# A change to a kernel

A Trainium2 kernel in raw Bass. Each change is traced through the code before it is run; then its result is given, and at the end why.

## The inputs

From the reference program:

~~~python
kernel_name = 'mk_vit_tower_d1_tok_img768_r4_a660a4'
~~~

The reference program's inputs, by name, type and shape:

~~~text
x: float32 [64, 3, 96, 96]
L0_tok_W: float32 [768, 192]
L0_attn_W_attn: float32 [576, 192]
L0_attn_b_attn: float32 [576]
L0_attn_W_o: float32 [192, 192]
L0_attn_b_o: float32 [192]
L0_ffn_router_w: float32 [8, 192]
L0_ffn_w1: float32 [8, 192, 768]
L0_ffn_b1: float32 [8, 768]
L0_ffn_w2: float32 [8, 768, 192]
L0_ffn_b2: float32 [8, 192]
~~~

## The kernel

This version passes the check below. Parts that the changes do not touch are left out, as marked.

~~~python
from contextlib import ExitStack
import numpy as np
import concourse.bass as bass
from concourse import mybir
F32 = mybir.dt.float32
F16 = mybir.dt.float16
BF16 = mybir.dt.bfloat16
U32 = mybir.dt.uint32
ALU = mybir.AluOpType
ACT = mybir.ActivationFunctionType
AX = mybir.AxisListType
B, CIN, IMG, PATCH = 64, 3, 96, 16
SIDE = IMG // PATCH
T = SIDE * SIDE
C, HEADS = 192, 12
HD = C // HEADS
E, F = 8, 768
DTOK = CIN * PATCH * PATCH
KT = DTOK // 128
TI = 3
TT = TI * T
NT = -(-B // TI)
HC = C // 2
HCP = 112
HH = HEADS // 2
GH = 3
NG = HEADS // GH
KEYS = GH * T
GC = GH * HD
VC = GC + GH
FC = F // 128
LAST = B * T - (NT - 1) * TT
TOPK = 2
ST_ = 128
NS = TOPK * B * T // ST_ + E - 1
ROW = C + 4
TOKEN, FIRST, GAP, SECOND = range(C, ROW)
SPARE = NS * ST_
S_X, S_W = 2.0 ** 8, 2.0 ** 10
S_XW = S_X * S_W
S_Q, S_V, S_P, S_G = 2.0 ** 6, 2.0 ** 8, 2.0 ** 12, 2.0 ** 6
EPS = 1e-5
PRODUCTS = [(0, 0), (0, 1), (1, 0)]
LAST_COLUMN = 2 * 127
LOADED = 8
CR = 2
def DONE(t):
    return t + 1 + CR
def FREE2(t):
    return t + 1
def FREE1(t):
    return t + CR
def build(nc, xt, wtok, wqkv, wo, wr, w1, w2, idf, idh, selq, causal, selv, hmask, vmask, vones, eid,
          before, tileno, tokens, real, empty, slots, yrows, out):
    ds = bass.ds
    ctx = ExitStack()
    with ctx:
        def sb(name, shape, dt=F32):
            return ctx.enter_context(nc.sbuf_tensor(name, shape, dt))
        def sem(name):
            return ctx.enter_context(nc.semaphore(name))
        H = sb("H", [TT, NT * C])
        XN = sb("XN", [HC + 1, NT * 4 * TT], F16)
        W1 = [sb(f"W1{p}", [HC + 1, E * 2 * F], F16) for p in "hl"]
        W2E = FC * C + C
        W2 = [sb(f"W2{p}", [128, E * W2E], F16) for p in "hl"]
        ST = sb("ST", [TT, NT * 6])
        MEAN = sb("MEAN", [TT, NT])
        VAR = sb("VAR", [TT, NT])
        DM = sb("DM", [TT, NT])
        SCALE = sb("SCALE", [128, 1])
        RS = sb("RS", [TT, NT])
        EPSV = sb("EPSV", [TT, 1])
        ONE = sb("ONE", [1, 128], F16)
        IDF = sb("IDF", [128, 128])
        IDH = sb("IDH", [128, 128], F16)
        SELQ = sb("SELQ", [T, TT], BF16)
        CAUS = sb("CAUS", [T, T], BF16)
        SELV = sb("SELV", [TT, TI * KEYS], F16)
        HM = sb("HM", [HC, HH * TT], F16)
        VM = sb("VM", [KEYS, C])
        VO = sb("VO", [KEYS, GH], F16)
        EID = sb("EID", [TT, E])
        WA = [sb(f"WA{p}", [HC + 1, 2 * 3 * C], F16) for p in "hl"]
        WO = [sb(f"WO{p}", [HC + 1, 2 * C], F16) for p in "hl"]
        WR = [sb(f"WR{p}", [HC, 2 * E], F16) for p in "hl"]
        WSTG = sb("WSTG", [128, 2 * F])
        REG = sb("REG", [128, max(6 * KT * TT, NT * ROW)])
        XW = KT * TT
        XHL = REG[:, 4 * XW:6 * XW].bitcast(F16)
        Y = [REG[0:TT, p * NT * C // 2:(p + 1) * NT * C // 2].bitcast(F16) for p in range(2)]
        RB = REG[0:TT, 0:NT * ROW]
        RBH = RB.bitcast(F16)
        KW = 2 * HH * TT
        KBR = sb("KBR", [128, 2 * KW])
        KB = [KBR[0:HC, p * KW:(p + 1) * KW].bitcast(F16) for p in range(2)]
        WT = [KBR[:, p * KT * C // 2:(p + 1) * KT * C // 2].bitcast(F16) for p in range(2)]
        cut = [0]
        def after(cols):
            cut[0] += cols
            return KBR[:, cut[0] - cols:cut[0]]
        XR = [after(C) for _ in range(2)]
        XM = [after(ROW - C) for _ in range(2)]
        YO = [after(C) for _ in range(2)]
        IDX = [after(1).bitcast(U32) for _ in range(2)]
        MATCH = [after(1) for _ in range(2)]
        GATE = [after(1) for _ in range(2)]
        BEFORE = after(64).bitcast(F16)[0:TT]
        ONES = after(64).bitcast(F16)[0:TT]
        TILENO, TOKENS, REAL = after(NS), after(NT)[0:TT], after(1)[0:TT]
        EXPF, EXPI = after(NS), after(NS).bitcast(mybir.dt.int32)
        PASSED = after(NS * (E - 1))
        CNTI = after(E).bitcast(mybir.dt.int32)
        CUM = [after(2 * E) for _ in range(2)]
        START = after(E)
        JUNK, JUNK2 = after(1), after(1)[0:1]
        DW = TI * (TT + T)
        PTR = sb("PTR", [128, 2 * NG * DW])
        PT = [PTR[0:KEYS, p * NG * DW:(p + 1) * NG * DW].bitcast(F16) for p in range(2)]
        SMALL = [(wtok, WT, 128, KT * C), (wqkv, WA, HC + 1, 6 * C), (wo, WO, HC + 1, 2 * C), (wr, WR, HC, 2 * E)]
        RAW, LANDED, at = [], [], 0
# ... lines 122 to 125 left out
        G = PTR[:, 0:2 * F]
        GP = [PTR[:, (2 + p) * F:(3 + p) * F].bitcast(F16) for p in range(2)]
        BATCHES, at = [], 0
# ... lines 129 to 133 left out
        XF = sb("XF", [TT, 2 * C])
        XP = sb("XP", [TT, 2 * 2 * C], F16)
        QM = [sb(f"QM{p}", [HC, 2 * 2 * DW], F16) for p in "hl"]
        KP = [sb(f"KP{p}", [HC, 2 * 2 * TT], F16) for p in "hl"]
        VP = [sb(f"VP{p}", [TT, 2 * C], F16) for p in "hl"]
        VB = [sb(f"VB{p}", [KEYS, 2 * TI * NG * VC], F16) for p in "hl"]
        LG = VB[0][:, 0:2 * NT * E].bitcast(F32)
        MX = sb("MX", [TT, 2 * HEADS])
        PR = sb("PR", [TT, 2 * HEADS * T])
        RD = sb("RD", [TT, 2 * HEADS])
        YF = sb("YF", [TT, 2 * C])
        YT = sb("YT", [HC + 1, 2 * 4 * ST_], F16)
        M8 = PR[:, 0:NT * E]
        I8 = PR[:, NT * E:2 * NT * E].bitcast(U32)
        OH = [WSTG[0:TT, n * NT * E:(n + 1) * NT * E] for n in range(2)]
        OWN = [WSTG[0:TT, (2 + n) * NT * E:(3 + n) * NT * E] for n in range(2)]
        SLOTS = WSTG[0:TT, 4 * NT * E:5 * NT * E]
        CHOSEN = WSTG[0:TT, 5 * NT * E:5 * NT * E + NT * E // 2].bitcast(F16)
        RT = PR[:, 2 * NT * E:2 * NT * E + 8 * NT]
        SLOTI = PR[:, 2 * NT * E + 8 * NT:2 * NT * E + 10 * NT].bitcast(U32)
        PSA = ctx.enter_context(nc.psum_tensor("PSA", [128, 8 * 512], F32))
        def bank(n, rows, cols, dt=F32):
            v = PSA[0:rows, n * 512:(n + 1) * 512]
            return (v.bitcast(dt) if dt != F32 else v)[:, 0:cols]
        const_in, consts_set = sem("const_in"), sem("consts_set")
        raw_in = [sem(f"raw_in{n}") for n in range(4)]
# ... lines 160 to 182 left out
        rank_mm, count, dispatched = sem("rank_mm"), sem("count"), sem("dispatched")
        rows_in = [sem(f"rows_in{n}") for n in range(2)]
        meta_in = [sem(f"meta_in{n}") for n in range(2)]
        match_done, gate_done, xr_mm, xt_done = sem("match_done"), sem("gate_done"), sem("xr_mm"), sem("xt_done")
        up_mm, gelu_done, gh_done, gl_done, down_mm, y_done = [sem(n) for n in ("up_mm", "gelu_done", "gh_done", "gl_done", "down_mm", "y_done")]
# ... lines 188 to 190 left out
        CONSTS = [(IDF, idf), (IDH, idh), (SELQ, selq), (CAUS, causal), (SELV, selv), (HM, hmask), (VM, vmask), (VO, vones), (EID, eid)]
        LATER = [(BEFORE, before), (TILENO, tileno), (TOKENS, tokens), (REAL, real)]
        ROUTED = 15
        FILLS = 12
        block = ctx.enter_context(nc.Block())
        def xs(slot, k):
            return REG[:, (2 * slot + k) * XW:(2 * slot + k + 1) * XW]
        def xhl(u, p):
            return XHL[:, (2 * u + p) * XW:(2 * u + p + 1) * XW]
        def htile(t):
            return H[:, ds(t * C, C)]
        def xn(t, p, c):
            return XN[:, ds(t * (4 * TT) + (2 * p + c) * TT, TT)]
        def diag(buf, u, n):
            return buf[:, u * n * DW:(u + 1) * n * DW].rearrange("p (b q) -> p b q", q=TT + T)[:, :, 0:T]
        def kbd(p, u):
            return KB[p][:, u * KW:(u + 1) * KW]
        def vbd(p, u):
            return VB[p][:, u * TI * NG * VC:(u + 1) * TI * NG * VC]
        def heads(ap):
            return ap.rearrange("p (h k) -> p h k", h=HEADS)
        def row_part(N, t, u, at, cols):
            return XP[:, u * 2 * C + at:u * 2 * C + at + cols] if N is N1 else RBH[:, ds(t * (2 * ROW) + at, cols)]
        PIECES = 2 * E
        N1_STEPS = (NT - 2) // 4
        W1_STEPS = PIECES // 2 - N1_STEPS
        W2_STEPS = (NT - 4) // 2 - W1_STEPS
        OP_STEPS = PIECES // 2 - W2_STEPS
        def w1_piece(work, i, u):
            at = (i * 2 + u) * F
            work(i * 2 + u, u, W1, at, WSTG[0:HC + 1, u * F:(u + 1) * F])
        def w2_piece(work, i, u):
            at = (i * 2 + u) * (W2E // 2)
            work(i * 2 + (u + PIECES), u, W2, at, WSTG[:, u * F:u * F + W2E // 2])
        @block.sync
        def _(sp):
            def patches(pair, slot):
                sp.dma_start(REG[:, slot * 2 * XW:(slot + 1) * 2 * XW].rearrange("p (t c) -> p t c", t=2),
                             xt[ds(pair * 2, 2), :, :].rearrange("t p c -> p t c")).then_inc(x_in[slot], 16)
            sp.dma_start(LANDED[0], wtok).then_inc(raw_in[0], 16)
            patches(0, 0)
            patches(1, 1)
            LOOPED = (NT // 2 - 3) // 2
            with sp.Fori(0, LOOPED) as i:
                for slot in range(2):
                    sp.wait_ge(xl_done, i * 4 + (2 * slot + 2 + CR))
                    patches(i * 2 + (2 + slot), slot)
            for n in range(1, len(SMALL)):
                sp.dma_start(LANDED[n], SMALL[n][0]).then_inc(raw_in[n], 16)
            for dst, src in CONSTS:
                sp.dma_start(dst[:, :], src).then_inc(const_in, 16)
            for pair in range(2 + 2 * LOOPED, NT // 2):
                sp.wait_ge(xl_done, 2 * (pair - 1) + CR)
                patches(pair, pair % 2)
            with sp.Fori(0, PIECES // 2) as i:
                for u in range(2):
                    sp.wait_ge(w_lo, i * 2 + (u + 1))
                    sp.dma_start(WSTG[0:HCP, u * F:(u + 1) * F], w1[:, ds((i * 2 + u) * F, F)]).then_inc(w_in[u], 16)
            with sp.Fori(0, PIECES // 2) as i:
                for u in range(2):
                    sp.wait_ge(w_lo, i * 2 + (PIECES + u + 1))
                    sp.dma_start(WSTG[:, u * F:u * F + W2E // 2], w2[:, ds((i * 2 + u) * (W2E // 2), W2E // 2)]).then_inc(w_in[u], 16)
            sp.dma_start(slots.rearrange("(p n) c -> p (n c)", p=ST_), empty.rearrange("(p n) c -> p (n c)", p=ST_)).then_inc(empty_in, 16)
            sp.wait_ge(s_mm, DONE(NT - 1))
            for dst, src in LATER:
                sp.dma_start(dst, src).then_inc(later_in, 16)
            sp.wait_ge(dispatched, 16 * TOPK * NT)
            sp.wait_ge(empty_in, 16)
            def load_rows(s, u, free):
                at = ds(s * ST_, ST_)
                if free:
                    sp.wait_ge(xr_mm, FREE2(s))
                sp.dma_start(XR[u], slots[at, 0:C]).then_inc(rows_in[u], 16)
                if free:
                    sp.wait_ge(gate_done, FREE2(s))
                sp.dma_start(XM[u], slots[at, C:ROW]).then_inc(meta_in[u], 16)
            load_rows(0, 0, False)
            load_rows(1, 1, False)
            with sp.Fori(0, (NS - 3) // 2) as i:
                for u in range(2):
                    load_rows(i * 2 + (2 + u), u, True)
            load_rows(NS - 1, 0, True)
            for u in range(2):
                sp.wait_ge(y_stored[u], 16 * ((NS + 1 - u) // 2))
            for n, (t, tiles, home) in enumerate(BATCHES):
                rows = yrows[t * TT * TOPK:min((t + tiles) * TT, B * T) * TOPK, :].rearrange("(t p k) c -> p t (k c)", t=tiles, k=TOPK)
                sp.dma_start(home.rearrange("p (t c) -> p t c", t=tiles), rows).then_inc(parts_in[n], 16)
            for n, (t, tiles, home) in enumerate(BATCHES):
                sp.wait_ge(summed, 2 * n + 2)
                sp.dma_start(out[t * TT:min((t + tiles) * TT, B * T), :].rearrange("(t p) c -> p t c", t=tiles),
                             H[0:home.shape[0], t * C:(t + tiles) * C].rearrange("p (t c) -> p t c", c=C)).then_inc(out_stored, 16)
            sp.wait_ge(out_stored, 16 * len(BATCHES))
        @block.gpsimd
        def _(gp):
            for s in (kbl_done, yl_done):
                gp.sem_inc(s, CR)
            fills = [(EPSV[:, :], EPS / S_X ** 2), (ONE[:, :], S_G), (SCALE[:, :], S_W), (XN[HC:HC + 1, :], 0.0),
                     (XN[HC:HC + 1, :].rearrange("p (t c) -> p t c", t=NT)[:, :, 0:2 * TT], S_X),
                     (YT[HC:HC + 1, :], 0.0), (YT[HC:HC + 1, :].rearrange("p (t c) -> p t c", t=2)[:, :, 0:2 * ST_], S_X)]
            fills += [(buf[p][:, :], 0.0) for buf in (QM, VB) for p in range(2)]
            for n, (dst, value) in enumerate(fills):
                if n:
                    gp.wait_ge(consts_set, n)
                nc.gpsimd.memset(dst, value).then_inc(consts_set, 1)
            gp.wait_ge(consts_set, len(fills))
            gp.wait_ge(const_in, 16 * len(CONSTS))
            nc.gpsimd.tensor_copy(VB[0][:, :].rearrange("p (n c) -> p n c", c=VC)[:, :, GC:VC],
                                  VO[:, :].unsqueeze(1).to_broadcast([KEYS, 2 * TI * NG, GH])).then_inc(consts_set, 1)
            gp.wait_ge(consts_set, FILLS)
            gp.wait_ge(small_lo, len(SMALL))
            nc.gpsimd.memset(PTR[:, :], 0.0).then_inc(pt_zero, 1)
            gp.sem_inc(w_lo, 2)
            def piece_low(n, u, to, at, raw):
                gp.wait_ge(w_hi, n + 1)
                nc.gpsimd.tensor_tensor(to[1][0:raw.shape[0], ds(at, raw.shape[1])], raw,
                                        to[0][0:raw.shape[0], ds(at, raw.shape[1])], ALU.subtract).then_inc(w_lo, 1)
            def keys_low(t, u):
                gp.wait_ge(kl_done, DONE(t))
                gp.wait_ge(s_mm, FREE2(t))
                nc.gpsimd.tensor_tensor(
                    kbd(1, u).rearrange("p (c h k) -> p c h k", c=2, h=HH),
                    KP[1][:, u * 2 * TT:(u + 1) * 2 * TT].rearrange("p (c k) -> p c k", c=2).unsqueeze(2).to_broadcast([HC, 2, HH, TT]),
                    HM[:, :].rearrange("p (h k) -> p h k", h=HH).unsqueeze(1).to_broadcast([HC, 2, HH, TT]),
                    ALU.mult).then_inc(kbl_done, 1)
            def y_low(t, u):
                gp.wait_ge(yh_done, t + 1)
                nc.gpsimd.tensor_tensor(Y[1][:, ds(t * C, C)], YF[:, u * C:(u + 1) * C], Y[0][:, ds(t * C, C)], ALU.subtract).then_inc(yl_done, 1)
            with gp.Fori(0, N1_STEPS) as i:
                for u in range(2):
                    w1_piece(piece_low, i, u)
            keys_low(0, 0)
            keys_low(1, 1)
            keys_low(2, 0)
            with gp.Fori(0, W1_STEPS) as i:
                for u in range(2):
                    t = i * 2 + (1 + u)
                    y_low(t - 1, u)
                    keys_low(t + 2, 1 - u)
                    w1_piece(piece_low, i + N1_STEPS, u)
            with gp.Fori(0, W2_STEPS) as i:
                for u in range(2):
                    t = i * 2 + (2 * W1_STEPS + 1 + u)
# ... lines 333 to 339 left out
            y_low(NT - 1, 1)
            with gp.Fori(0, OP_STEPS) as i:
                for u in range(2):
                    w2_piece(piece_low, i + W2_STEPS, u)
# ... lines 344 to 351 left out
            for t in range(NT):
                n = TT if t < NT - 1 else LAST
                for k in range(TOPK):
                    gp.indirect_dma_start(out=slots, out_offset=bass.IndirectOffsetOnAxis(ap=SLOTI[0:n, k * NT + t:k * NT + t + 1], axis=0),
                                          in_=RB[0:n, t * ROW:(t + 1) * ROW], in_offset=None).then_inc(dispatched, 16)
            def store_rows(s, u, first=False):
                if not first:
                    gp.wait_ge(store_turn, s)
                gp.wait_ge(y_done, DONE(s))
                nc.gpsimd.tensor_tensor(JUNK[0:1, :], CUM[0][0:1, 0:1], CUM[0][0:1, 0:1], ALU.add).then_inc(store_turn, 1)
                gp.indirect_dma_start(out=yrows, out_offset=bass.IndirectOffsetOnAxis(ap=IDX[u], axis=0),
                                      in_=YO[u], in_offset=None).then_inc(y_stored[u], 16)
            store_rows(0, 0, True)
            with gp.Fori(0, (NS - 1) // 2) as i:
                for v in (1, 2):
                    store_rows(i * 2 + v, v % 2)
        @block.scalar
        def _(act):
            for s in (xh_done, h_done, N1[1], N1[4], qh_done, kh_done, vh_done, p_done, pth_done, yt_done, N2[1], N2[4], gelu_done, gh_done):
                act.sem_inc(s, CR)
            def small_hi_part(n):
                act.wait_ge(raw_in[n], 16)
                nc.scalar.activation(SMALL[n][1][0][:, :], RAW[n], ACT.Copy, scale=S_W).then_inc(small_hi, 1)
            small_hi_part(0)
            def patch_hi(t, u, slot, k, landed):
                act.wait_ge(x_in[slot], landed)
                act.wait_ge(emb_mm, FREE2(t))
                nc.scalar.activation(xhl(u, 0), xs(slot, k), ACT.Copy, scale=S_X).then_inc(xh_done, 1)
            def h_out(t, u):
                act.wait_ge(emb_mm, DONE(t))
                nc.scalar.activation(htile(t), bank(u, TT, C), ACT.Copy, scale=1 / S_XW).then_inc(h_done, 1)
            patch_hi(0, 0, 0, 0, 16)
            with act.Fori(0, (NT - 2) // 4) as i:
                for v in range(4):
                    t, ahead = i * 4 + v, v + 1
                    patch_hi(t + 1, ahead % 2, ahead // 2 % 2, ahead % 2, i * 16 + (16 if ahead < 4 else 32))
                    h_out(t, v % 2)
            patch_hi(NT - 1, 1, 0, 1, 16 * (NT // 4 + 1))
# ... lines 390 to 393 left out
            def deviation(mv, done):
                act.wait_ge(mv, 6)
                nc.scalar.activation(RS[:, :], VAR[:, :], ACT.Sqrt, bias=EPSV[:, 0:1], scale=1 / (C * S_X ** 2)).then_inc(done, 1)
            def norm_hi(N, t, u):
                act.wait_ge(N[0], DONE(t))
                act.wait_ge(N[3], FREE2(t))
                nc.scalar.activation(row_part(N, t, u, 0, C), XF[:, u * C:(u + 1) * C], ACT.Copy).then_inc(N[1], 1)
            def norm_out(N, t, u):
                act.wait_ge(N[3], DONE(t))
                if N is N1:
                    nc.scalar.activation(XN[0:HC, ds(t * (4 * TT), 4 * TT)], bank(2 + u, HC, 4 * TT, F16), ACT.Copy).then_inc(N[4], 1)
                else:
                    act.wait_ge(r_mm, FREE2(t))
                    nc.scalar.activation(YT[0:HC, u * 4 * ST_:(u + 1) * 4 * ST_].rearrange("p (n q) -> p n q", q=ST_)[:, :, 0:TT],
                                         bank(2 + u, HC, 4 * TT, F16).rearrange("p (n q) -> p n q", q=TT), ACT.Copy).then_inc(N[4], 1)
            def piece_hi(n, u, to, at, raw):
                act.wait_ge(w_in[u], (n - u) * 8 + 16)
                nc.scalar.activation(raw, raw, ACT.Copy, scale=S_W).then_inc(w_scaled, 1)
                act.wait_ge(w_scaled, n + 1)
                nc.scalar.activation(to[0][0:raw.shape[0], ds(at, raw.shape[1])], raw, ACT.Copy).then_inc(w_hi, 1)
            def norm(N, pieces):
                norm_hi(N, 0, 0)
                with act.Fori(0, N1_STEPS) as i:
                    for v in range(4):
                        norm_hi(N, i * 4 + (v + 1), (v + 1) % 2)
                        norm_out(N, i * 4 + v, v % 2)
                        if pieces and v % 2:
                            w1_piece(piece_hi, i, v // 2)
                norm_hi(N, NT - 1, 1)
                norm_out(N, NT - 2, 0)
                norm_out(N, NT - 1, 1)
            act.wait_ge(consts_set, 1)
            deviation(mv_done, sd_done)
            norm(N1, True)
            def qkv_hi(t, u):
                act.wait_ge(qk_mm, DONE(t))
# ... lines 430 to 440 left out
            def exps(t, u):
                act.wait_ge(sub_done, DONE(t))
                pr = PR[:, u * HEADS * T:(u + 1) * HEADS * T]
                nc.scalar.activation(pr, pr, ACT.Exp, scale=HD ** -0.5 / S_Q ** 2).then_inc(p_done, 1)
            def y_hi(t, u):
                act.wait_ge(yf_done, DONE(t))
                nc.scalar.activation(Y[0][:, ds(t * C, C)], YF[:, u * C:(u + 1) * C], ACT.Copy).then_inc(yh_done, 1)
            def probs_hi(t, u):
                act.wait_ge(pt_mm, DONE(t))
                act.wait_ge(o_mm, FREE2(t))
                nc.scalar.activation(diag(PT[0], u, NG), bank(3, KEYS, NG * TT).rearrange("p (b q) -> p b q", q=T), ACT.Copy,
                                     scale=S_P).then_inc(pth_done, 1)
# ... lines 453 to 458 left out
            probs_hi(0, 0)
            with act.Fori(0, W1_STEPS) as i:
                for u in range(2):
                    t = i * 2 + (1 + u)
# ... lines 463 to 466 left out
                    w1_piece(piece_hi, i + N1_STEPS, u)
            with act.Fori(0, W2_STEPS) as i:
                for u in range(2):
                    t = i * 2 + (2 * W1_STEPS + 1 + u)
# ... lines 471 to 485 left out
            def y_out(t, u):
                    act.wait_ge(yt_mm, DONE(t))
                    act.wait_ge(op_mm, FREE2(t))
                    nc.scalar.activation(YT[0:HC, u * 4 * ST_:(u + 1) * 4 * ST_].rearrange("p (n q) -> p n q", q=ST_)[:, :, 0:TT],
                                         bank(u, HC, 4 * TT, F16).rearrange("p (n q) -> p n q", q=TT), ACT.Copy).then_inc(yt_done, 1)
            with act.Fori(0, OP_STEPS) as i:
                for v in range(4):
                    y_out(i * 4 + v, v % 2)
                    if v % 2:
                        w2_piece(piece_hi, i + W2_STEPS, v // 2)
            with act.Fori(0, (NT - 4 * OP_STEPS) // 4) as i:
                for v in range(4):
                    y_out(i * 4 + (4 * OP_STEPS + v), v % 2)
            for t in range(NT // 4 * 4, NT):
                y_out(t, t % 2)
            deviation(mv2_done, sd2_done)
            norm(N2, False)
            act.wait_ge(route, 3)
            nc.scalar.activation(RT[:, NT:2 * NT], RT[:, 0:NT], ACT.Exp, scale=1 / S_XW).then_inc(gap_exp, 1)
            nc.scalar.activation(JUNK2, EPSV[0:1, :], ACT.Gelu).then_inc(gap_exp, 1)
            def hidden(s, u):
                g = G[:, u * F:(u + 1) * F]
                act.wait_ge(up_mm, DONE(s))
                act.wait_ge(gl_done, FREE2(s))
                nc.scalar.activation(g.rearrange("p (h c) -> p h c", h=2),
                                     PSA[:, 2 * u * 512:(2 * u + 2) * 512].rearrange("p (h c) -> p h c", h=2)[:, :, 0:F // 2],
                                     ACT.Gelu, scale=1 / S_XW).then_inc(gelu_done, 1)
                act.wait_ge(gelu_done, DONE(s))
                act.wait_ge(down_mm, FREE2(s))
                nc.scalar.activation(GP[0][:, u * F:(u + 1) * F], g, ACT.Copy, scale=S_G).then_inc(gh_done, 1)
# ... lines 516 to 520 left out
        def _(dve):
# ... lines 522 to 524 left out
            def low(dst, src, scale, hi):
                return nc.vector.scalar_tensor_tensor(dst, src, scale, hi, ALU.mult, ALU.subtract)
            def small_lo_part(n):
                dve.wait_ge(small_hi, n + 1)
                low(SMALL[n][1][1][:, :], RAW[n], S_W, SMALL[n][1][0][:, :]).then_inc(small_lo, 1)
            small_lo_part(0)
            def patch_lo(t, u, slot, k):
                dve.wait_ge(xh_done, DONE(t))
                low(xhl(u, 1), xs(slot, k), S_X, xhl(u, 0)).then_inc(xl_done, 1)
            def stats(t, st):
                nc.vector.bn_stats(ST[:, ds(t * 6, 6)], htile(t)).then_inc(st, 1)
            def variances(st, mv):
                s = ST[:, :].rearrange("p (t c) -> p t c", c=6)
                dve.wait_ge(st, DONE(NT - 1))
                nc.vector.tensor_tensor(MEAN[:, :], s[:, :, 1], s[:, :, 4], ALU.add).then_inc(mv, 1)
                nc.vector.tensor_tensor(DM[:, :], s[:, :, 1], s[:, :, 4], ALU.subtract).then_inc(mv, 1)
                nc.vector.tensor_tensor(VAR[:, :], s[:, :, 2], s[:, :, 5], ALU.add).then_inc(mv, 1)
                dve.wait_ge(mv, 3)
                nc.vector.tensor_scalar(MEAN[:, :], MEAN[:, :], 0.5, None, ALU.mult).then_inc(mv, 1)
                nc.vector.scalar_tensor_tensor(DM[:, :], DM[:, :], 0.25 * C, DM[:, :], ALU.mult, ALU.mult).then_inc(mv, 1)
                dve.wait_ge(mv, 5)
                nc.vector.tensor_tensor(VAR[:, :], VAR[:, :], DM[:, :], ALU.add).then_inc(mv, 1)
# ... lines 547 to 560 left out
            def norm_row(N, t, u):
                dve.wait_ge(N[2], FREE2(t))
                nc.vector.tensor_scalar(XF[:, u * C:(u + 1) * C], htile(t), MEAN[:, ds(t, 1)], RS[:, ds(t, 1)],
                                        ALU.subtract, ALU.mult).then_inc(N[0], 1)
            def norm_lo(N, t, u):
                dve.wait_ge(N[1], DONE(t))
                nc.vector.tensor_tensor(row_part(N, t, u, C, C), XF[:, u * C:(u + 1) * C],
                                        row_part(N, t, u, 0, C), ALU.subtract).then_inc(N[2], 1)
            def norm(N, sd, rs):
                dve.wait_ge(sd, 1)
                nc.vector.reciprocal(RS[:, :], RS[:, :]).then_inc(rs, 1)
                dve.wait_ge(rs, 1)
                norm_row(N, 0, 0)
            norm(N1, sd_done, rs_done)
            with dve.Fori(0, (NT - 2) // 4) as i:
                for v in range(4):
                    norm_row(N1, i * 4 + (v + 1), (v + 1) % 2)
# ... lines 578 to 596 left out
            def shift(t, u):
                dve.wait_ge(s_mm, DONE(t))
                dve.wait_ge(sub_done, FREE2(t))
                mx = MX[:, u * HEADS:(u + 1) * HEADS]
                nc.vector.tensor_reduce(mx, heads(bank(2, TT, HEADS * T)), AX.X, ALU.max).then_inc(mx_done, 1)
                dve.wait_ge(mx_done, DONE(t))
                dve.wait_ge(pt_mm, FREE2(t))
                nc.vector.tensor_tensor(heads(PR[:, u * HEADS * T:(u + 1) * HEADS * T]), heads(bank(2, TT, HEADS * T)),
                                        mx.unsqueeze(2).to_broadcast([TT, HEADS, T]), ALU.subtract).then_inc(sub_done, 1)
            def values(t, u):
                dve.wait_ge(vr_mm, DONE(t))
                dve.wait_ge(o_mm, FREE2(t))
                for p, done in ((0, vbh_done), (1, vbl_done)):
                    nc.vector.tensor_tensor(
                        vbd(p, u).rearrange("p (b g c) -> p b g c", b=TI, g=NG)[:, :, :, 0:GC],
                        PSA[0:KEYS, 4 * 512:7 * 512].rearrange("p (b c) -> p b c", b=TI)[:, :, p * C:(p + 1) * C].rearrange("p b (g c) -> p b g c", g=NG),
                        VM[:, :].rearrange("p (g c) -> p g c", g=NG).unsqueeze(1).to_broadcast([KEYS, TI, NG, GC]),
                        ALU.mult).then_inc(done, 1)
            def probs_lo(t, u):
                dve.wait_ge(pth_done, DONE(t))
                low(diag(PT[1], u, NG), bank(3, KEYS, NG * TT).rearrange("p (b q) -> p b q", q=T), S_P, diag(PT[0], u, NG)).then_inc(ptl_done, 1)
            def outputs(t, u):
                dve.wait_ge(o_mm, DONE(t))
                o = bank(7, TT, NG * VC).rearrange("p (g c) -> p g c", g=NG)
                rd = RD[:, u * HEADS:(u + 1) * HEADS].rearrange("p (g h) -> p g h", g=NG)
                dve.wait_ge(yf_done, FREE2(t))
                nc.vector.reciprocal(rd, o[:, :, GC:VC]).then_inc(rd_done, 1)
                dve.wait_ge(rd_done, DONE(t))
                dve.wait_ge(yl_done, FREE2(t))
                nc.vector.tensor_tensor(
                    YF[:, u * C:(u + 1) * C].rearrange("p (g h d) -> p g h d", g=NG, h=GH),
                    o[:, :, 0:GC].rearrange("p g (h d) -> p g h d", h=GH),
                    rd.unsqueeze(3).to_broadcast([TT, NG, GH, HD]), ALU.mult).then_inc(yf_done, 1)
# ... lines 630 to 636 left out
            probs_lo(0, 0)
            with dve.Fori(0, (NT - 4) // 2) as i:
                for u in range(2):
                    t = i * 2 + (1 + u)
# ... lines 641 to 659 left out
            def residual(t, u):
                dve.wait_ge(op_mm, DONE(t))
                nc.vector.scalar_tensor_tensor(htile(t), bank(2 + u, TT, C), 1 / S_XW, htile(t), ALU.mult, ALU.add).then_inc(h2_done, 1)
            residual(0, 0)
            with dve.Fori(0, (NT - 2) // 4) as i:
                for v in range(4):
                    t = i * 4 + (1 + v)
# ... lines 667 to 676 left out
            def logits(t, u):
                dve.wait_ge(r_mm, DONE(t))
                nc.vector.tensor_copy(LG[:, ds(t * E, E)], bank(4 + u, TT, E)).then_inc(lg_done, 1)
            norm_row(N2, 1, 1)
            norm_lo(N2, 0, 0)
            norm_row(N2, 2, 0)
            norm_lo(N2, 1, 1)
            with dve.Fori(0, (NT - 4) // 6) as i:
                for v in range(6):
                    t = i * 6 + (2 + v)
# ... lines 687 to 715 left out
            def routed(n):
                dve.wait_ge(route, n)
# ... lines 718 to 722 left out
            last = CHOSEN[:, (NT - 1) * E:NT * E]
            nc.vector.tensor_scalar(last, last, REAL[:, 0:1], None, ALU.mult).then_inc(route, 1)
            carry = RB.rearrange("p (t c) -> p t c", c=ROW)
            dve.wait_ge(gap_exp, 1)
            nc.vector.tensor_scalar(col[4], col[1], 1.0, S_G * S_W, ALU.add, ALU.mult).then_inc(route, 1)
# ... lines 728 to 737 left out
            dve.wait_ge(ones_set, 3)
            nc.vector.tensor_scalar(CNTI, bank(7, ST_, E), float(ST_ - 1), None, ALU.add).then_inc(count, 1)
            dve.wait_ge(count, 1)
            nc.vector.tensor_scalar(CNTI, CNTI, 7, None, ALU.logical_shift_right).then_inc(count, 1)
            dve.wait_ge(count, 2)
            nc.vector.tensor_copy(CUM[0][:, E:2 * E], CNTI).then_inc(count, 1)
# ... lines 744 to 748 left out
            cum = CUM[1]
            nc.vector.tensor_scalar(START, cum[:, E - 1:2 * E - 1], float(ST_), None, ALU.mult).then_inc(count, 1)
            passed = PASSED.rearrange("p (s e) -> p s e", e=E - 1)
            nc.vector.tensor_tensor(passed, TILENO.unsqueeze(2).to_broadcast([ST_, NS, E - 1]),
                                    cum[:, E:2 * E - 1].unsqueeze(1).to_broadcast([ST_, NS, E - 1]), ALU.is_ge).then_inc(count, 1)
            dve.wait_ge(count, 7)
            nc.vector.tensor_tensor(SLOTS.rearrange("p (t e) -> p t e", e=E), bank(6, TT, NT * E).rearrange("p (t e) -> p t e", e=E),
# ... lines 756 to 765 left out
            nc.vector.tensor_copy(EXPI, EXPF).then_inc(count, 1)
            def rows_out(s, u):
                dve.wait_ge(xr_mm, DONE(s))
                dve.wait_ge(up_mm, FREE2(s))
                nc.vector.tensor_copy(YT[0:HC, u * 4 * ST_:(u + 1) * 4 * ST_], bank(6 + u, HC, 4 * ST_, F16)).then_inc(xt_done, 1)
            def hidden_lo(s, u):
                dve.wait_ge(gh_done, DONE(s))
                g = slice(u * F, (u + 1) * F)
                low(GP[1][:, g], G[:, g], S_G, GP[0][:, g]).then_inc(gl_done, 1)
            def gates(s, u, landed, stored=None):
                dve.wait_ge(meta_in[u], landed)
                if stored is not None:
                    dve.wait_ge(y_stored[u], stored)
                nc.vector.tensor_tensor(MATCH[u], XM[u][:, 1:2], EXPF[:, ds(s, 1)], ALU.is_equal).then_inc(match_done, 1)
                dve.wait_ge(match_done, 2 * s + 1)
                nc.vector.tensor_tensor(IDX[u], XM[u][:, 0:1], MATCH[u], ALU.subtract).then_inc(match_done, 1)
                nc.vector.scalar_tensor_tensor(GATE[u], MATCH[u], XM[u][:, 2:3], XM[u][:, 3:4], ALU.mult, ALU.add).then_inc(gate_done, 1)
            def gated(s, u):
                dve.wait_ge(down_mm, DONE(s))
                dve.wait_ge(gate_done, DONE(s))
                dve.wait_ge(match_done, 2 * s + 2)
                nc.vector.tensor_scalar(YO[u], bank(4 + u, ST_, C), GATE[u][:, 0:1], None, ALU.mult).then_inc(y_done, 1)
            dve.wait_ge(count, 15)
            rows_out(0, 0)
            gates(0, 0, 16)
            rows_out(1, 1)
            hidden_lo(0, 0)
            def step(s, u, landed, stored=None):
                rows_out(s + 2, u)
                hidden_lo(s + 1, 1 - u)
                gated(s, u)
                gates(s + 1, 1 - u, landed, stored)
            step(0, 0, 16)
            with dve.Fori(0, (NS - 3) // 2) as i:
                for v in (1, 2):
                    step(i * 2 + v, v % 2, i * 16 + 32, i * 16 + 16)
            hidden_lo(NS - 1, 0)
            gated(NS - 2, 1)
            gates(NS - 1, 0, 16 * (NS // 2 + 1), 16 * (NS // 2))
            gated(NS - 1, 0)
            for n, (t, tiles, home) in enumerate(BATCHES):
                dve.wait_ge(parts_in[n], 16)
                part = home.rearrange("p (t k c) -> p t k c", t=tiles, k=TOPK)
                for k in range(TOPK):
                    if k:
                        dve.wait_ge(summed, 2 * n + 1)
                    h = H[0:home.shape[0], t * C:(t + tiles) * C].rearrange("p (t c) -> p t c", c=C)
                    nc.vector.tensor_tensor(h, h, part[:, :, k, :], ALU.add).then_inc(summed, 1)
        @block.tensor
        def _(pe):
            for s in (emb_mm, N1[3], qk_mm, v_mm, s_mm, pt_mm, vr_mm, o_mm, yt_mm, op_mm, N2[3], r_mm, up_mm, down_mm, xr_mm):
                pe.sem_inc(s, CR)
            def embed(t, u):
                pe.wait_ge(xl_done, DONE(t))
                pe.wait_ge(h_done, FREE2(t))
                n = 0
                for k in range(KT):
                    for a, b in PRODUCTS:
                        ins = nc.tensor.matmul(bank(u, TT, C), xhl(u, a)[:, k * TT:(k + 1) * TT], WT[b][:, k * C:(k + 1) * C],
                                               start=n == 0, stop=n == 3 * KT - 1)
                        n += 1
                ins.then_inc(emb_mm, 1)
            pe.wait_ge(small_lo, 1)
            with pe.Fori(0, NT // 2) as i:
                for u in range(2):
                    embed(i * 2 + u, u)
            def norm_transpose(N, t, u):
                pe.wait_ge(N[2], DONE(t))
                pe.wait_ge(N[4], FREE2(t))
                for p in range(2):
                    for c in range(2):
                        n = 2 * p + c
                        ins = nc.tensor.transpose(bank(2 + u, HC, 4 * TT, F16)[:, n * TT:(n + 1) * TT],
                                                  row_part(N, t, u, n * HC, HC), IDH[0:TT, 0:TT])
                ins.then_inc(N[3], 1)
            pe.wait_ge(const_in, 16 * len(CONSTS))
            with pe.Fori(0, NT // 2) as i:
                for u in range(2):
                    norm_transpose(N1, i * 2 + u, u)
# ... lines 845 to 863 left out
            def scores(t, u):
# ... lines 865 to 867 left out
                pe.wait_ge(sub_done, FREE1(t))
                nc.tensor.matmul(bank(2, TT, HEADS * T), SELQ[:, :], CAUS[:, :].unsqueeze(1).to_broadcast([T, HEADS, T]), start=True, stop=False)
                for c in range(2):
                    for b in range(TI):
                        for p, q in PRODUCTS:
                            at = (2 * u + c) * DW + b * TT
                            keys = kbd(q, u).rearrange("p (c h k) -> p c h k", c=2, h=HH)[:, c, :, b * T:(b + 1) * T]
                            ins = nc.tensor.matmul(bank(2, TT, HEADS * T)[:, c * HH * T:(c + 1) * HH * T], QM[p][:, at:at + TT], keys,
                                                   start=False, stop=(c, b, p) == (1, TI - 1, 1))
                ins.then_inc(s_mm, 1)
            def transpose_probs(t, u):
                pe.wait_ge(p_done, DONE(t))
                pe.wait_ge(ptl_done, FREE1(t))
                for g in range(NG):
                    at = u * HEADS * T + g * KEYS
                    ins = nc.tensor.transpose(bank(3, KEYS, NG * TT)[:, g * TT:(g + 1) * TT], PR[:, at:at + KEYS], IDF[0:TT, 0:TT])
                ins.then_inc(pt_mm, 1)
            def spread_values(t, u):
                pe.wait_ge(vl_done, DONE(t))
                pe.wait_ge(vbl_done, FREE1(t))
                for b in range(TI):
                    for p in range(2):
                        ins = nc.tensor.matmul(bank(4 + b, KEYS, 2 * C)[:, p * C:(p + 1) * C], SELV[:, b * KEYS:(b + 1) * KEYS],
                                               VP[p][:, u * C:(u + 1) * C], start=True, stop=True)
                ins.then_inc(vr_mm, 1)
            def outputs(t, u):
# ... lines 894 to 915 left out
            transpose_probs(0, 0)
            with pe.Fori(0, (NT - 4) // 2) as i:
                for u in range(2):
                    t = i * 2 + (1 + u)
# ... lines 920 to 938 left out
            def transpose_y(t, u):
                pe.wait_ge(yl_done, DONE(t))
                pe.wait_ge(yt_done, FREE2(t))
                for p in range(2):
                    for c in range(2):
                        n = 2 * p + c
                        ins = nc.tensor.transpose(bank(u, HC, 4 * TT, F16)[:, n * TT:(n + 1) * TT], Y[p][:, ds(t * C + c * HC, HC)], IDH[0:TT, 0:TT])
                ins.then_inc(yt_mm, 1)
            def project(t, u):
                pe.wait_ge(yt_done, DONE(t))
                pe.wait_ge(h2_done, FREE2(t))
                n = 0
                for c in range(2):
                    for a, b in PRODUCTS:
                        at = u * 4 * ST_ + (2 * a + c) * ST_
                        ins = nc.tensor.matmul(bank(2 + u, TT, C), YT[:, at:at + TT], WO[b][:, c * C:(c + 1) * C], start=n == 0, stop=n == 5)
                        n += 1
                ins.then_inc(op_mm, 1)
            pe.wait_ge(ptl_done, DONE(NT - 1))
            pe.wait_ge(vl_done, DONE(NT - 1))
            transpose_y(0, 0)
            with pe.Fori(0, (NT - 2) // 4) as i:
                for v in range(4):
                    transpose_y(i * 4 + (v + 1), (v + 1) % 2)
# ... lines 963 to 966 left out
            def router(t, u):
                pe.wait_ge(N2[4], DONE(t))
                pe.wait_ge(lg_done, FREE2(t))
                n = 0
                for c in range(2):
                    for a, b in PRODUCTS:
                        at = u * 4 * ST_ + (2 * a + c) * ST_
                        ins = nc.tensor.matmul(bank(4 + u, TT, E), YT[0:HC, at:at + TT], WR[b][:, c * E:(c + 1) * E], start=n == 0, stop=n == 5)
                        n += 1
                ins.then_inc(r_mm, 1)
            pe.wait_ge(h2_done, DONE(NT - 1))
            norm_transpose(N2, 0, 0)
            with pe.Fori(0, (NT - 2) // 4) as i:
                for v in range(4):
                    norm_transpose(N2, i * 4 + (v + 1), (v + 1) % 2)
# ... lines 982 to 987 left out
            pe.wait_ge(later_in, 16 * len(LATER))
            nc.tensor.matmul(bank(6, TT, NT * E), BEFORE[:, 0:TT], CHOSEN, start=True, stop=False)
            for d in range(1, NT):
                nc.tensor.matmul(bank(6, TT, NT * E)[:, d * E:NT * E], ONES[:, 0:TT], CHOSEN[:, 0:(NT - d) * E], start=False, stop=d == NT - 1)
            for t in range(NT):
                ins = nc.tensor.matmul(bank(7, ST_, E), ONES, CHOSEN[:, t * E:(t + 1) * E], start=t == 0, stop=t == NT - 1)
            ins.then_inc(rank_mm, 1)
            def transpose_rows(s, u, landed):
                pe.wait_ge(rows_in[u], landed)
                pe.wait_ge(xt_done, FREE2(s))
                x = XR[u].bitcast(F16)
                for n in range(4):
                    ins = nc.tensor.transpose(bank(6 + u, HC, 4 * ST_, F16)[:, n * ST_:(n + 1) * ST_], x[:, n * HC:(n + 1) * HC], IDH[:, :])
                ins.then_inc(xr_mm, 1)
            def w1_at(e, f):
                return {(p, c): W1[p][:, ds(e * (2 * F) + (c * F + f * 128), 128)] for p in range(2) for c in range(2)}
            def w2_at(e, f):
                if f == FC:
                    return [W2[p][0:1, ds(e * W2E + FC * C, C)] for p in range(2)]
                return [W2[p][:, ds(e * W2E + f * C, C)] for p in range(2)]
            def address(ap, skip):
                start = nc.lookup_mloc(ap.tensor).addr + skip
                nc.lower_val(ap.offset * 2 + start, [mybir.EngineType.PE])
            def up_addresses(e, f):
                for ap in w1_at(e, f).values():
                    address(ap, LAST_COLUMN)
            def down_addresses(e, f):
                for ap in w2_at(e, f):
                    address(ap, 0)
            def up(s, u, e):
                pe.wait_ge(xt_done, DONE(s))
                pe.wait_ge(gelu_done, FREE2(s))
                for f in range(FC):
                    w = f % (FC // 2) * ST_
                    weights = w1_at(e, f)
                    k = 0
                    for c in range(2):
                        for a, b in PRODUCTS:
                            at = u * 4 * ST_ + (2 * b + c) * ST_
                            ins = nc.tensor.matmul(bank(2 * u + f // (FC // 2), 128, FC // 2 * ST_)[:, w:w + ST_],
                                                   weights[a, c], YT[:, at:at + ST_], start=k == 0, stop=k == 5)
                            k += 1
                    down_addresses(e, f)
                down_addresses(e, FC)
                ins.then_inc(up_mm, 1)
            def down(s, u, e, ahead):
                pe.wait_ge(gl_done, DONE(s))
                pe.wait_ge(y_done, FREE2(s))
                for f in range(FC):
                    weights = w2_at(e, f)
                    for a, b in PRODUCTS:
                        at = (u * FC + f) * ST_
                        nc.tensor.matmul(bank(4 + u, ST_, C), GP[a][:, at:at + ST_], weights[b],
                                         start=(f, a, b) == (0, 0, 0), stop=False)
                    if ahead is not None:
                        up_addresses(ahead, f)
                for p in range(2):
                    ins = nc.tensor.matmul(bank(4 + u, ST_, C), ONE[:, :], w2_at(e, FC)[p], start=False, stop=p == 1)
                ins.then_inc(down_mm, 1)
            def experts(s, n):
                return nc.values_load_multi_w_load_instructions(EXPI[0:1, ds(s, n)], [mybir.EngineType.PE],
                                                                min_val=0, max_val=E - 1,
                                                                skip_runtime_bounds_check_because="the table counts E - 1 comparisons")[1]
            pe.wait_ge(count, 15)
            pe.wait_ge(route, ROUTED)
            transpose_rows(0, 0, 16)
            transpose_rows(1, 1, 16)
            expert = {}
            def load_experts(s):
                n = min(LOADED, NS - s)
                expert.update(zip(range(s, s + n), experts(s, n)))
            load_experts(0)
            for f in range(FC):
                up_addresses(expert[0], f)
            up(0, 0, expert[0])
            for s in range(NS):
                u = s % 2
                if s + 2 in range(LOADED, NS, LOADED):
                    load_experts(s + 2)
                if s + 1 < NS:
                    if s == 0:
                        for f in range(FC):
                            up_addresses(expert[1], f)
                    up(s + 1, 1 - u, expert[s + 1])
                if s + 2 < NS:
                    transpose_rows(s + 2, u, 16 * ((s + 2) // 2 + 1))
                down(s, u, expert[s], expert[s + 2] if s + 2 < NS else None)
def kernel(**inputs):
    import ml_dtypes
    import concourse.bacc as bacc
    from concourse.bass_utils import run_bass_kernel_spmd
    def arr(name):
        return np.asarray(inputs[name])
    def ones_row(w, bias):
        cols = w.shape[1]
        r = np.zeros((HCP, 2, cols), w.dtype)
        r[0:HC] = w.reshape(2, HC, cols).transpose(1, 0, 2)
        r[HC, 1] = bias
        return r.reshape(HCP, 2 * cols)
    x = arr("x").reshape(B, CIN, SIDE, PATCH, SIDE, PATCH).transpose(0, 2, 4, 3, 5, 1).reshape(B * T, DTOK)
    xp = np.zeros((NT * TT, DTOK), x.dtype)
    xp[0:B * T] = x
    w1 = arr("L0_ffn_w1")
    w1p = np.stack([ones_row(w1[e], arr("L0_ffn_b1")[e]) for e in range(E)], 1)
    w2 = arr("L0_ffn_w2")
    w2p = np.zeros((128, E, FC + 1, C), w2.dtype)
    w2p[:, :, 0:FC] = w2.reshape(E, FC, 128, C).transpose(2, 0, 1, 3)
    w2p[0, :, FC] = arr("L0_ffn_b2")
    key = np.arange(KEYS)
    ch = np.arange(C)
    tok = np.arange(TT)
    data = {
        "xt": xp.reshape(NT, TT, KT, 128).transpose(0, 3, 2, 1).reshape(NT, 128, KT * TT),
        "wtok": arr("L0_tok_W").reshape(KT, 128, C).transpose(1, 0, 2).reshape(128, KT * C),
        "wqkv": ones_row(arr("L0_attn_W_attn").T, arr("L0_attn_b_attn")),
        "wo": ones_row(arr("L0_attn_W_o").T, arr("L0_attn_b_o")),
        "wr": arr("L0_ffn_router_w").T.reshape(2, HC, E).transpose(1, 0, 2).reshape(HC, 2 * E),
        "w1": w1p.reshape(HCP, E * 2 * F),
        "w2": w2p.reshape(128, E * (FC + 1) * C),
        "idf": np.eye(128, dtype=np.float32),
        "idh": np.eye(128, dtype=np.float16),
        "selq": (np.arange(T)[:, None] == tok[None, :] % T).astype(ml_dtypes.bfloat16),
        "causal": np.where(np.arange(T)[:, None] >= np.arange(T)[None, :], 0.0, -1e30).astype(ml_dtypes.bfloat16),
        "selv": np.stack([tok[:, None] == b * T + key[None, :] % T for b in range(TI)], 1).reshape(TT, TI * KEYS).astype(np.float16),
        "hmask": np.repeat(np.arange(HC)[:, None] // HD == np.arange(HH)[None, :], TT, 1).astype(np.float16),
        "vmask": (key[:, None] // T == ch[None, :] // HD % GH).astype(np.float32),
        "vones": (key[:, None] // T == np.arange(GH)[None, :]).astype(np.float16),
        "before": (tok[:, None] < np.arange(128)[None, :]).astype(np.float16),
        "tileno": np.tile(np.arange(NS), (ST_, 1)).astype(np.float32),
        "tokens": (2 * (np.arange(NT)[None, :] * TT + tok[:, None]) + 1).astype(np.float32),
        "real": (tok[:, None] < LAST).astype(np.float32),
        "empty": np.concatenate([np.zeros((NS * ST_, C)), TOPK * B * T + np.arange(NS * ST_)[:, None], -np.ones((NS * ST_, 1)), np.zeros((NS * ST_, 2))], 1).astype(np.float32),
        "eid": np.tile(np.arange(E), (TT, 1)).astype(np.float32),
    }
    nc = bacc.Bacc("TRN2", target_bir_lowering=False, num_devices=1)
    arrays, args = {}, []
    for name in ("eid", "before", "tileno", "tokens", "real", "empty"):
        data[name] = data.pop(name)
    for name, a in data.items():
        arrays[name] = np.ascontiguousarray(a)
        args.append(nc.dram_tensor(name, a.shape, mybir.dt.from_np(a.dtype), kind="ExternalInput").ap())
    args.append(nc.dram_tensor("slots", (NS * ST_, ROW), F32, kind="Internal").ap())
    args.append(nc.dram_tensor("yrows", (TOPK * B * T + SPARE, C), F32, kind="Internal").ap())
    args.append(nc.dram_tensor("out", (B * T, C), F32, kind="ExternalOutput").ap())
    build(nc, *args)
    r = run_bass_kernel_spmd(nc, [arrays], core_ids=[0])
    return np.asarray(r.results[0]["out"]).reshape(B, T, C)
~~~

## The check

Each version is built for the chip and then run in the instruction-level simulator with its race detector on. The run must end, and the outputs must be finite and agree with the reference within bounds. A version can fail by a data race, a semaphore race, a deadlock, NaN or inf, wrong values, a read of memory that it has not written, or a refusal by the build. The simulator fills memory that was never written with NaN and refuses most reads of bytes that still belong to an earlier tile.

## Change 1, to the kernel above

~~~diff
--- before.py
+++ after.py
@@ -257,19 +257,26 @@
             sp.wait_ge(dispatched, 16 * TOPK * NT)
             sp.wait_ge(empty_in, 16)
             def load_rows(s, u, free):
-                at = ds(s * ST_, ST_)
                 if free:
                     sp.wait_ge(xr_mm, FREE2(s))
-                sp.dma_start(XR[u], slots[at, 0:C]).then_inc(rows_in[u], 16)
+                sp.dma_start(XR[u], slots[ds(s * ST_, ST_), 0:C]).then_inc(rows_in[u], 16)
+            def load_meta(s, u, free):
                 if free:
                     sp.wait_ge(gate_done, FREE2(s))
-                sp.dma_start(XM[u], slots[at, C:ROW]).then_inc(meta_in[u], 16)
+                sp.dma_start(XM[u], slots[ds(s * ST_, ST_), C:ROW]).then_inc(meta_in[u], 16)
             load_rows(0, 0, False)
             load_rows(1, 1, False)
-            with sp.Fori(0, (NS - 3) // 2) as i:
-                for u in range(2):
-                    load_rows(i * 2 + (2 + u), u, True)
+            load_meta(0, 0, False)
+            load_meta(1, 1, False)
+            load_rows(2, 0, True)
+            load_rows(3, 1, True)
+            with sp.Fori(0, (NS - 5) // 2) as i:
+                for u in range(2):
+                    load_rows(i * 2 + (4 + u), u, True)
+                    load_meta(i * 2 + (2 + u), u, True)
             load_rows(NS - 1, 0, True)
+            for s in range(NS - 3, NS):
+                load_meta(s, s % 2, True)
             for u in range(2):
                 sp.wait_ge(y_stored[u], 16 * ((NS + 1 - u) // 2))
             for n, (t, tiles, home) in enumerate(BATCHES):
@@ -790,19 +797,24 @@
             gates(0, 0, 16)
             rows_out(1, 1)
             hidden_lo(0, 0)
+            rows_out(2, 0)
+            hidden_lo(1, 1)
+            rows_out(3, 1)
             def step(s, u, landed, stored=None):
-                rows_out(s + 2, u)
-                hidden_lo(s + 1, 1 - u)
                 gated(s, u)
                 gates(s + 1, 1 - u, landed, stored)
+                hidden_lo(s + 2, u)
+                rows_out(s + 4, u)
             step(0, 0, 16)
-            with dve.Fori(0, (NS - 3) // 2) as i:
+            with dve.Fori(0, (NS - 5) // 2) as i:
                 for v in (1, 2):
                     step(i * 2 + v, v % 2, i * 16 + 32, i * 16 + 16)
-            hidden_lo(NS - 1, 0)
-            gated(NS - 2, 1)
-            gates(NS - 1, 0, 16 * (NS // 2 + 1), 16 * (NS // 2))
-            gated(NS - 1, 0)
+            for s in range(NS - 4, NS):
+                gated(s, s % 2)
+                if s + 1 < NS:
+                    gates(s + 1, 1 - s % 2, 16 * ((s + 1) // 2 + 1), 16 * ((s + 1) // 2))
+                if s + 2 < NS:
+                    hidden_lo(s + 2, s % 2)
             for n, (t, tiles, home) in enumerate(BATCHES):
                 dve.wait_ge(parts_in[n], 16)
                 part = home.rearrange("p (t k c) -> p t k c", t=tiles, k=TOPK)
@@ -1014,7 +1026,7 @@
             def down_addresses(e, f):
                 for ap in w2_at(e, f):
                     address(ap, 0)
-            def up(s, u, e):
+            def up(s, u, e, below):
                 pe.wait_ge(xt_done, DONE(s))
                 pe.wait_ge(gelu_done, FREE2(s))
                 for f in range(FC):
@@ -1027,8 +1039,10 @@
                             ins = nc.tensor.matmul(bank(2 * u + f // (FC // 2), 128, FC // 2 * ST_)[:, w:w + ST_],
                                                    weights[a, c], YT[:, at:at + ST_], start=k == 0, stop=k == 5)
                             k += 1
-                    down_addresses(e, f)
-                down_addresses(e, FC)
+                    if below is not None:
+                        down_addresses(below, f)
+                if below is not None:
+                    down_addresses(below, FC)
                 ins.then_inc(up_mm, 1)
             def down(s, u, e, ahead):
                 pe.wait_ge(gl_done, DONE(s))
@@ -1057,21 +1071,22 @@
                 n = min(LOADED, NS - s)
                 expert.update(zip(range(s, s + n), experts(s, n)))
             load_experts(0)
+            for s in range(2):
+                for f in range(FC):
+                    up_addresses(expert[s], f)
+                up(s, s, expert[s], None)
+                transpose_rows(s + 2, s, 32)
             for f in range(FC):
-                up_addresses(expert[0], f)
-            up(0, 0, expert[0])
+                up_addresses(expert[2], f)
             for s in range(NS):
                 u = s % 2
-                if s + 2 in range(LOADED, NS, LOADED):
-                    load_experts(s + 2)
-                if s + 1 < NS:
-                    if s == 0:
-                        for f in range(FC):
-                            up_addresses(expert[1], f)
-                    up(s + 1, 1 - u, expert[s + 1])
+                if s + 3 in range(LOADED, NS, LOADED):
+                    load_experts(s + 3)
                 if s + 2 < NS:
-                    transpose_rows(s + 2, u, 16 * ((s + 2) // 2 + 1))
-                down(s, u, expert[s], expert[s + 2] if s + 2 < NS else None)
+                    up(s + 2, u, expert[s + 2], expert[s])
+                if s + 4 < NS:
+                    transpose_rows(s + 4, u, 16 * ((s + 4) // 2 + 1))
+                down(s, u, expert[s], expert[s + 3] if s + 3 < NS else None)
 def kernel(**inputs):
     import ml_dtypes
     import concourse.bacc as bacc
~~~

### Trace

1. The diff, hunk by hunk.
 - Sync: `load_rows` is split into `load_rows` (XR[u], `rows_in`, waits `xr_mm`) and `load_meta` (XM[u], `meta_in`, waits `gate_done`). Rows are now issued two slots ahead of meta, with a new prologue, loop bound and tail.
 - Vector: `rows_out` (banks 6+u to YT[u]) runs four slots ahead and `hidden_lo` (GP[1]) two ahead of `gated`. The loop bound becomes (NS - 5) // 2 and the tail is a Python loop.
 - Tensor, `up`: new argument `below`, whose W2 addresses are prepared instead of those of `e`.
 - Tensor, main loop: `up(s+2)`, `transpose_rows(s+4)`, `down(s)`; `load_experts(s+3)`; `up_addresses` for s+3.

2. Constants. NS = 2·64·36/128 + 7 = 43. With a starting credit of 2, DONE(s) = s+3 means that slot s is finished, and FREE2(s) = s+1 means that slot s-2 is finished. The credits of `xt_done`, `gate_done`, `y_done` and `gl_done` lie in omitted lines 522-524. The diff does not touch them, and the same formulas are used.

3. Sync coverage. Rows: 0, 1, 2, 3, then i = 0..18 gives 4..41, then 42. Meta: 0, 1, then 2..39, then range(40, 43) gives 40, 41, 42 with parities 0, 1, 0. Each slot is loaded once, on its own parity.

4. Can rows(4) overwrite XR[0] before its reader? It waits `xr_mm` ≥ 5, three transposes past the credit, so slot 2 has been read. Rows(2) waits 3, so slot 0 has been read. Two row DMAs of one parity are never in flight together, because the transpose that releases the second had waited for the first. The Trainium skill warns about two DMAs in flight sharing a semaphore; that case does not arise for `rows_in`. Meta(2) waits `gate_done` ≥ 3, so gates(0) has finished, and it had itself waited for `meta_in[0]` ≥ 16.

5. Landed counts for rows. Slots 2 and 3 wait 32, two loads per parity. Slot 4 waits 16·3 = 48 for rows 0, 2, 4. Slot 23 waits 16·12 = 192 for 1, 3, ..., 23. Slot 42 waits 16·22 = 352 for the 22 even slots. All match.

6. Vector coverage. `rows_out`: 0, 1, 2, 3, then step(0) gives 4 and steps 1..38 give 5..42. `hidden_lo`: 0, 1, then 2..40 from the steps, then 41 at s = 39 and 42 at s = 40. `gated`: 0..38, then 39..42. `gates`: 0, 1..39, then 40, 41, 42. Nothing is skipped or doubled. The order gates(s), gated(s), gates(s+1) stays, so the `match_done` counts 2s+1 and 2s+2 still name the right increments.

7. Gate counts. In the loop, i = 0, v = 1 calls gates(2): meta 32, stored 16, meaning meta 0 and 2 landed and store 0 done. i = 18, v = 2 is s = 38 and calls gates(39, 1): meta 18·16+32 = 320, which is 20 odd loads, and stored 304, which is 19 stores (1..37). Tail: gates(40): 336 and 320; gates(41): 336 and 320; gates(42): 352 and 336. Even stores through 40 number 21, so 336 is right. These waits still protect IDX[u], and YO[u] too, since gated(s) follows gates(s).

8. Can rows_out(s+4) overwrite YT[u] while up(s+2) reads it? It waits `up_mm` ≥ FREE2(s+4) = s+5, which requires up(s+2) complete. For slot 2 the wait is 3, so up(0) is complete. Transpose(s+4) into bank 6+u waits `xt_done` ≥ s+5, so rows_out(s+2) has been read out. The other parity uses the other bank, so no bank collision.

9. Banks 0-3 and the GP buffers. up(s+2) writes banks 2u and 2u+1 after `gelu_done` ≥ FREE2(s+2), so gelu(s) has read them. gelu(s+2) waits `gl_done` for slot s, so G[u] is free. gh(s+2) waits `down_mm` for slot s, so GP[0][u] is free; hidden_lo(s+2) follows gh(s+2), so GP[1][u] inherits that. down(s) writes bank 4+u after `y_done` for s-2. Running up one slot further ahead leaves every two-deep buffer guarded.

10. Start-up order. Tensor: transposes 0, 1; up(0); transpose 2; up(1); transpose 3; up(2); transpose 4; down(0). Vector: rows_out 0, gates 0, rows_out 1, hidden_lo 0, rows_out 2, hidden_lo 1, rows_out 3, gated 0. Transpose 2 needs rows(2) and rows_out(0), both available. rows_out(2) needs transpose 2 and up(0). hidden_lo(1) needs up(1), which needs only rows_out(1). up(2) needs rows_out(2) and gelu(0). down(0) needs hidden_lo(0). No back edge appears.

11. Is there a cycle in steady state? up(s+2) needs rows_out(s+2), in Vector step s-2 behind hidden_lo(s). That needs up(s) and down(s-2), both earlier on Tensor. Transpose(s+4) needs rows(s+4), behind meta(s+1), which waits for gates(s-1). Those lie in Vector step s-2 behind gated(s-2), hence down(s-2), and need store s-3. All precede Tensor step s. On Scalar, gelu(s) follows gh(s-1), needing down(s-3), also earlier. At the end, s = 41 and 42 run only `down`, needing hidden_lo(41) and hidden_lo(42), which need down(39) and down(40). The slot calls of Scalar's loop are in omitted lines 516-520; the diff leaves them alone.

12. Expert values. `load_experts` runs at s+3 = 8, 16, 24, 32, 40, so s = 5, 13, 21, 29, 37. At s = 5, up(7) uses `expert[7]` and down(5) prepares `expert[8]`, just loaded. The last load has n = min(8, 3) = 3, giving 40, 41, 42. No key is missing. Does `expert[5]` survive the load? Its W2 addresses are formed afterwards. The former code also formed addresses of `expert[7]` after loading 8..15, so separate values are already relied on, and each call's results go under new keys.

13. Register demand. Previously the down addresses of s (14) and s+1 (14) overlapped the 24 up addresses. Now one set of 14 overlaps 24, with about one more expert value live. Demand falls. For s = 41 and 42 no `up` prepares W2 addresses, but `w2_at` gives the matmul the same access pattern, so the address is formed at use. That costs time only, as far as the printed lines show.

14. End. Sync reads `yrows` after both `y_stored` totals, 16·22 and 16·21. Those follow gated(42) and gated(41), hence every `down`, so reuse of buffers as `home` stays ordered. No allocation changed.

15. Weighing. The riskiest new access is the early write of YT[u] by rows_out(s+4), closed by `dve.wait_ge(up_mm, FREE2(s))`. Next come the deeper queue orders, which close without a cycle. The remaining doubt is the builder's register handling and the unseen credits. The forecast is a pass.

Verdict before the run: it passes the check (chance of passing: 90 in 100).

### Result

The version passed the check. It also gave the right result on a Trainium2 chip.

## Why change 1 passed

A near version deadlocked:

~~~text
DeadlockException: Deadlock detected!
simulate(): machine quiescent with 7 timeline(s) still parked — deadlock:
  Core 0: DVE waits for PE, PE waits for SP, SP waits for DVE.
  The program has branches, so an instruction said to be still to come may never run.
  Core 0: DVE is stuck at I-2382 (EventSemaphore, just before kernel.py:787): down_mm (Sem190) is 2 and must be >= 3. PE I-4475 (Matmult, kernel.py:1052) would add 1, but comes 37 instructions after I-4353, where PE is stuck; 42 more instructions would add to it.
[cut]
~~~

From that version to this one:

~~~diff
--- before.py
+++ after.py
@@ -258,17 +258,24 @@
             sp.wait_ge(empty_in, 16)
             def load_rows(s, u, free):
-                at = ds(s * ST_, ST_)
                 if free:
                     sp.wait_ge(xr_mm, FREE2(s))
-                sp.dma_start(XR[u], slots[at, 0:C]).then_inc(rows_in[u], 16)
+                sp.dma_start(XR[u], slots[ds(s * ST_, ST_), 0:C]).then_inc(rows_in[u], 16)
+            def load_meta(s, u, free):
                 if free:
                     sp.wait_ge(gate_done, FREE2(s))
-                sp.dma_start(XM[u], slots[at, C:ROW]).then_inc(meta_in[u], 16)
+                sp.dma_start(XM[u], slots[ds(s * ST_, ST_), C:ROW]).then_inc(meta_in[u], 16)
             load_rows(0, 0, False)
             load_rows(1, 1, False)
-            with sp.Fori(0, (NS - 3) // 2) as i:
-                for u in range(2):
-                    load_rows(i * 2 + (2 + u), u, True)
+            load_meta(0, 0, False)
+            load_meta(1, 1, False)
+            load_rows(2, 0, True)
+            load_rows(3, 1, True)
+            with sp.Fori(0, (NS - 5) // 2) as i:
+                for u in range(2):
+                    load_rows(i * 2 + (4 + u), u, True)
+                    load_meta(i * 2 + (2 + u), u, True)
             load_rows(NS - 1, 0, True)
+            for s in range(NS - 3, NS):
+                load_meta(s, s % 2, True)
             for u in range(2):
                 sp.wait_ge(y_stored[u], 16 * ((NS + 1 - u) // 2))
~~~

The change could most easily have broken where `transpose_rows(s + 4, ...)` now precedes `down(s)` on the tensor queue, so rows s+4 must land before `gated(s)` can run. What keeps this safe is the split: `load_meta(1, 1, False)` is the last meta load ahead of rows 4. In the loop, `load_rows(i * 2 + (4 + u), u, True)` precedes `load_meta(i * 2 + (2 + u), u, True)`. Rows s+4 therefore follow meta s+1, whose wait `FREE2(s + 1)` = s+2 needs gates(s-1), which on the vector queue come after gated(s-2) but before gated(s-1).

In the near version each slot's meta load follows its own rows. Rows 4 queue behind meta 3, which waits `gate_done` ≥ 4, that is gates(1). `step(0, 0, 16)` places gates(1) after gated(0), which waits `down_mm` ≥ 3. Down(0) stands behind transpose 4, which waits for rows 4. The message agrees: `down_mm` is 2, and DVE, PE and SP wait in a ring. The part printed does not name the waits holding PE and SP at the stop; likely these are `rows_in[0]` ≥ 48 and `gate_done` ≥ 4.

The rule, from the code and message, is that a wait holds back everything later on its queue. This version passed in the simulator and, separately, gave the right result on the chip.

The trace in hindsight. The forecast was right. Step 11 decided it: it places rows(s+4) "behind meta(s+1), which waits for gates(s-1)", exactly what the near version violates. Step 10 is false at "up(1), which needs only rows_out(1)": up(1) also stands behind `transpose_rows(2, 0, 32)` in the tensor queue, so it needs rows 2 as well; the order still closes. Step 10 also leaves out rows 4 for transpose 4, which step 11 supplies. Step 15 ranks the YT write first, although the load order was the tighter place. Steps 2 and 11 leaned on left-out credits and scalar calls, and steps 12 and 13 partly on how the builder handles registers; the pass settles those doubts for this version.

To carry over. When a change moves a consumer further ahead in a software pipeline, trace the load queue that feeds it: any load sharing that queue, with a wait on a later stage, must not stand ahead of the load the consumer needs to let that stage run.
